# First full version of a hand-synchronised graph-attention kernel with residual layernorm: resident split-float32r keys and values, a pipelined preparation phase and a two-tile software pipeline over five engines

A Trainium2 kernel in raw Bass, reviewed for correctness before it was run.

## The reference

~~~python
import numpy as np
import jax
import jax.numpy as jnp
def _softmax(x, axis=-1):
    return jax.nn.softmax(x, axis=axis)
def _gelu(x):
    return jax.nn.gelu(x, approximate=True)
def _silu(x):
    return jax.nn.silu(x)
def _sigmoid(x):
    return jax.nn.sigmoid(x)
def _layernorm(x, axis=-1, eps=1e-05):
    m = jnp.mean(x, axis=axis, keepdims=True)
    v = jnp.var(x, axis=axis, keepdims=True)
    return (x - m) / jnp.sqrt(v + eps)
def _scatter_add(tgt, idx, src, axis=0):
    return tgt.at[idx].add(src)
def _segment_sum(src, seg, n):
    return jax.ops.segment_sum(src, seg, n)
kernel_name = 'mk_adj_resnorm_d1_adj_r2_15dd5a'
def setup_inputs(seed: int=0):
    np.random.seed(seed)
    _w = jnp.asarray
    def _rec_inputs():
        import jax
        import jax.numpy as jnp
        _gk = jax.random.key(seed)
        x = -1.394e-06 + 0.9999 * jax.random.normal(jax.random.fold_in(_gk, 1), (4096, 256), jnp.float32)
        _a = jax.random.bernoulli(jax.random.fold_in(_gk, 2), 0.00390625, (4096, 4096))
        _a = jnp.logical_or(_a, jnp.swapaxes(_a, -1, -2))
        _a = jnp.logical_or(_a, jnp.eye(4096, dtype=bool))
        adj = _a
        return (x, adj)
    x, adj = _rec_inputs()
    def _L0_gnn_setup():
        import jax, jax.numpy as jnp
        import numpy as np
        import math
        N = 4096
        D_IN = 256
        LOCAL_D = 256
        GLOBAL_D = 256
        key = jax.random.key(seed)
        ks = jax.random.split(key, 16)
        s = 1.0 / math.sqrt(D_IN)
        adj = jax.random.bernoulli(ks[0], 0.01, (N, N))
        adj = adj | jnp.eye(N, dtype=bool)
        return {'adj_matrix': adj, 'x': jax.random.normal(ks[1], (N, D_IN), jnp.float32), 'masked_x': jax.random.normal(ks[2], (N, D_IN), jnp.float32), 'Wlq': jax.random.normal(ks[3], (D_IN, LOCAL_D), jnp.float32) * s, 'Wlk': jax.random.normal(ks[4], (D_IN, LOCAL_D), jnp.float32) * s, 'Wlv': jax.random.normal(ks[5], (D_IN, D_IN), jnp.float32) * s, 'blv': jax.random.normal(ks[6], (D_IN,), jnp.float32) * 0.01, 'Wgq': jax.random.normal(ks[7], (D_IN, GLOBAL_D), jnp.float32) * s, 'Wgk': jax.random.normal(ks[8], (D_IN, GLOBAL_D), jnp.float32) * s, 'Wgv': jax.random.normal(ks[9], (D_IN, D_IN), jnp.float32) * s, 'bgv': jax.random.normal(ks[10], (D_IN,), jnp.float32) * 0.01, 'Wes': jax.random.normal(ks[11], (D_IN, 1), jnp.float32) * s, 'Wev': jax.random.normal(ks[12], (D_IN, D_IN), jnp.float32) * s, 'bev': jax.random.normal(ks[13], (D_IN,), jnp.float32) * 0.01}
    _L0_gnn_all = _L0_gnn_setup()
    _L0_gnn_in = {k: v for k, v in _L0_gnn_all.items() if k in ('masked_x', 'Wlq', 'Wlk', 'Wlv', 'blv', 'Wgq', 'Wgk', 'Wgv', 'bgv', 'Wes', 'Wev', 'bev')}
    del _L0_gnn_all
    return {'x': x, 'adj': adj, 'L0_gnn_masked_x': _L0_gnn_in['masked_x'], 'L0_gnn_Wlq': _L0_gnn_in['Wlq'], 'L0_gnn_Wlk': _L0_gnn_in['Wlk'], 'L0_gnn_Wlv': _L0_gnn_in['Wlv'], 'L0_gnn_blv': _L0_gnn_in['blv'], 'L0_gnn_Wgq': _L0_gnn_in['Wgq'], 'L0_gnn_Wgk': _L0_gnn_in['Wgk'], 'L0_gnn_Wgv': _L0_gnn_in['Wgv'], 'L0_gnn_bgv': _L0_gnn_in['bgv'], 'L0_gnn_Wes': _L0_gnn_in['Wes'], 'L0_gnn_Wev': _L0_gnn_in['Wev'], 'L0_gnn_bev': _L0_gnn_in['bev']}
def reference(x, adj, L0_gnn_masked_x, L0_gnn_Wlq, L0_gnn_Wlk, L0_gnn_Wlv, L0_gnn_blv, L0_gnn_Wgq, L0_gnn_Wgk, L0_gnn_Wgv, L0_gnn_bgv, L0_gnn_Wes, L0_gnn_Wev, L0_gnn_bev):
    import jax
    import jax.numpy as jnp
    def _L0_gnn_ref(adj_matrix, x, masked_x, Wlq, Wlk, Wlv, blv, Wgq, Wgk, Wgv, bgv, Wes, Wev, bev):
        import jax, jax.numpy as jnp
        import numpy as np
        import math
        N = 4096
        D_IN = 256
        LOCAL_D = 256
        GLOBAL_D = 256
        scale = 1.0 / math.sqrt(D_IN)
        x_bar = jnp.mean(x, axis=0, keepdims=True)
        lQ = masked_x @ Wlq
        lK = x @ Wlk
        lV = x @ Wlv + blv
        gQ = masked_x @ Wgq
        gK = x_bar @ Wgk
        gV = x_bar @ Wgv + bgv
        es = masked_x @ Wes
        eV = masked_x @ Wev + bev
        local_scores = lQ @ lK.T * scale
        local_scores = jnp.where(adj_matrix, local_scores, jnp.float32(-1000000000.0))
        global_scores = gQ @ gK.T * scale
        max_score = jnp.maximum(jnp.max(local_scores, axis=1, keepdims=True), jnp.maximum(global_scores, es))
        le = jnp.exp(local_scores - max_score)
        ge = jnp.exp(global_scores - max_score)
        ee = jnp.exp(es - max_score)
        denom = jnp.sum(le, axis=-1, keepdims=True) + ge + ee
        res = le / denom @ lV + ge / denom * gV + ee / denom * eV
        x_recon = jnp.maximum(res, masked_x)
        return x_recon
    x = _layernorm(x + _L0_gnn_ref(adj, x, L0_gnn_masked_x, L0_gnn_Wlq, L0_gnn_Wlk, L0_gnn_Wlv, L0_gnn_blv, L0_gnn_Wgq, L0_gnn_Wgk, L0_gnn_Wgv, L0_gnn_bgv, L0_gnn_Wes, L0_gnn_Wev, L0_gnn_bev), axis=-1)
    return x
_drawn_inputs = setup_inputs
def setup_inputs(seed=0):
    import zlib
    import numpy as np
    out = dict(_drawn_inputs(seed))
    spreads = {}
    factors = {'L0_gnn_blv': 8.0,
     'L0_gnn_Wgq': 64.0,
     'L0_gnn_Wgk': 64.0,
     'L0_gnn_Wgv': 64.0,
     'L0_gnn_bgv': 64.0,
     'L0_gnn_Wes': 2.816,
     'L0_gnn_bev': 41.158}
    for name, (base, spread) in spreads.items():
        noise = np.random.default_rng([zlib.crc32(name.encode()), seed]).standard_normal(out[name].shape)
        drawn = base * np.exp(spread * noise) if base else spread * noise
        out[name] = jnp.asarray(drawn.astype(out[name].dtype))
    for name, factor in factors.items():
        out[name] = (out[name] * factor).astype(out[name].dtype)
    return out
~~~

## The kernel

A first version; none has passed the check yet.

The kernel folds Wlq and Wlk into one matrix, keeps x transposed and the values resident in SBUF as float32r high and low halves, and streams 32 row tiles of masked softmax, value mixing, residual and layernorm. A preparation phase transposes x in eight blocks of 512 keys and projects the values, with PE, ScalarE and VectorE working on alternating buffers and PSUM banks. The main phase overlaps scores, mask, exponentials, weight transposes, value matmuls and row finishing across neighbouring tiles. All ordering is done with explicit counting semaphores, and several counts are shifted by one so that no wait value is negative.

~~~python
from contextlib import ExitStack
import concourse.bass as bass
from concourse import mybir
from concourse.alu_op_type import AluOpType as ALU
F32 = mybir.dt.float32
F32R = mybir.dt.float32r
U8 = mybir.dt.uint8
ACT = mybir.ActivationFunctionType
AX_X = mybir.AxisListType.X
P = 128
N = 4096
D = 256
C = D // P
TILES = N // P
PAIRS = TILES // 2
KEYS = 512
BLOCKS = N // KEYS
SUB = KEYS // P
PIECES = 4
PIECE = N // PIECES
SCALE = D ** -0.5
MASKED = 1.0e9
LOWEST = -3.0e38
EPS = 1.0e-5
ROWS_DONE = 10
S_BANK, T_BANK, O_BANK, Q_BANK, E_BANK = 0, 2, 4, 6, 7
def back(i, par, n):
    return i - (n + 1 - par) // 2, (par - n) % 2
def exists(i):
    return not isinstance(i, int) or 0 <= i < PAIRS
def at_least(engine, semaphore, value):
    if not isinstance(value, int) or value > 0:
        engine.wait_ge(semaphore, value)
def gnn_resnorm(nc, x, adj, masked_x, wlq, wlk, wlv, blv, wgq, wgk, wgv, bgv, wes, wev, bev, out):
    with ExitStack() as ctx:
        def sb(name, shape, dt, where=ctx):
            return where.enter_context(nc.sbuf_tensor(name, shape, dt))
        def sem(name):
            return ctx.enter_context(nc.semaphore(name))
        xt_hi = sb("xt_hi", [P, C, N], F32R)
        xt_lo = sb("xt_lo", [P, C, N], F32R)
        val = sb("val", [P, N // P, 2 * D], F32R)
        ident = sb("ident", [P, P], F32)
        a_hi = sb("a_hi", [P, C, D], F32R)
        a_lo = sb("a_lo", [P, C, D], F32R)
        we_hi = sb("we_hi", [P, C, D + 2], F32R)
        we_lo = sb("we_lo", [P, C, D + 2], F32R)
        bias_pick = sb("bias_pick", [P, P], F32R)
        bias_e = sb("bias_e", [P, D + 2], F32R)
        gv = sb("gv", [P, D], F32)
        minus_half = sb("minus_half", [P, 1], F32)
        adj_in = [sb("adj_in0", [P, N], U8)]
        m_in = sb("m_in", [P, 2, D], F32)
        mt_hi = sb("mt_hi", [P, C, 2 * P], F32R)
        mt_lo = sb("mt_lo", [P, C, 2 * P], F32R)
        qt_hi = [sb(f"qt_hi{k}", [P, C, P], F32R) for k in range(2)]
        qt_lo = [sb(f"qt_lo{k}", [P, C, P], F32R) for k in range(2)]
        prep = ExitStack()
        raw = {k: sb(f"raw_{k}", [P, C, D], F32, prep) for k in ("wlq", "wlk", "wgq", "wgk", "wgv")}
        wq_t = sb("wq_t", [P, C, D], F32, prep)
        wk_t = sb("wk_t", [P, C, D], F32, prep)
        x_in = [sb(f"x_in{k}", [P, SUB, D], F32, prep) for k in range(2)]
        xs_hi = [sb(f"xs_hi{k}", [P, C, KEYS], F32R, prep) for k in range(2)]
        xs_lo = [sb(f"xs_lo{k}", [P, C, KEYS], F32R, prep) for k in range(2)]
        raw["wlv"] = sb("raw_wlv", [P, C, D], F32, prep)
        raw["we"] = sb("raw_we", [P, C, D + 2], F32, prep)
        wv_hi = sb("wv_hi", [P, C, D], F32R, prep)
        wv_lo = sb("wv_lo", [P, C, D], F32R, prep)
        raw_bias = sb("raw_bias", [P, 2, D], F32, prep)
        low_bias = sb("low_bias", [P, 2, D], F32R, prep)
        bias_v = sb("bias_v", [P, D], F32R, prep)
        bgv_all = sb("bgv_all", [P, D], F32, prep)
        xsum = sb("xsum", [P, C, BLOCKS], F32, prep)
        xtot = sb("xtot", [P, C], F32, prep)
        xmean = sb("xmean", [P, C, P], F32, prep)
        gk = sb("gk", [P, C], F32, prep)
        prep.close()
        score = [sb(f"score{k}", [P, N], F32) for k in range(2)]
        adj_in.append(sb("adj_in1", [P, N], U8))
        pt_hi = [sb(f"pt_hi{k}", [P, KEYS], F32R) for k in range(2)]
        pt_lo = [sb(f"pt_lo{k}", [P, KEYS], F32R) for k in range(2)]
        fin_in = [sb(f"fin_in{k}", [P, 2, D], F32) for k in range(2)]
        ev = [sb(f"ev{k}", [P, D + 2 + BLOCKS], F32) for k in range(2)]
        neg_max = [sb(f"neg_max{k}", [P, 1], F32) for k in range(2)]
        parts = [sb(f"parts{k}", [P, PIECES + 2], F32) for k in range(2)]
        den = sb("den", [P, 1], F32)
        rden = sb("rden", [P, 1], F32)
        acc = sb("acc", [P, D], F32)
        stats = sb("stats", [P, 6], F32)
        mean_var = sb("mean_var", [P, 2], F32)
        var_eps = sb("var_eps", [P, 1], F32)
        rstd = sb("rstd", [P, 1], F32)
        y = [sb(f"y{k}", [P, D], F32) for k in range(2)]
        ps = ctx.enter_context(nc.psum_tensor("ps", [P, 8, KEYS], F32))
        consts_ready = sem("consts_ready")
        wl_loaded = sem("wl_loaded")
        wv_loaded = sem("wv_loaded")
        wg_loaded = sem("wg_loaded")
        x_loaded = [sem(f"x_loaded{k}") for k in range(2)]
        prep_pe = sem("prep_pe")
        prep_dve = sem("prep_dve")
        xt_ready = sem("xt_ready")
        xs_hi_ready = sem("xs_hi_ready")
        xs_ready = sem("xs_ready")
        v_ready = sem("v_ready")
        v_hi_ready = sem("v_hi_ready")
        v_split = sem("v_split")
        x_stored = sem("x_stored")
        adj_loaded = [sem(f"adj_loaded{k}") for k in range(2)]
        m_loaded = sem("m_loaded")
        fin_loaded = [sem(f"fin_loaded{k}") for k in range(2)]
        out_stored = [sem(f"out_stored{k}") for k in range(2)]
        bias_ready = sem("bias_ready")
        s_ready = sem("s_ready")
        s_masked = sem("s_masked")
        max_ready = sem("max_ready")
        exp_ready = sem("exp_ready")
        ge_ready = sem("ge_ready")
        t_ready = sem("t_ready")
        pt_hi_ready = sem("pt_hi_ready")
        pt_ready = sem("pt_ready")
        pv_done = sem("pv_done")
        mt_ready = sem("mt_ready")
        mt_hi_ready = sem("mt_hi_ready")
        mt_split = sem("mt_split")
        q_ready = sem("q_ready")
        qt_hi_ready = sem("qt_hi_ready")
        qt_split = sem("qt_split")
        e_ready = sem("e_ready")
        e_copied = sem("e_copied")
        row_step = sem("row_step")
        var_ready = sem("var_ready")
        rstd_ready = sem("rstd_ready")
        block = ctx.enter_context(nc.Block())
        x_blocks = x.rearrange("(b a p) d -> b p a d", a=SUB, p=P)
        m_pairs = masked_x.rearrange("(i a p) d -> i p a d", a=2, p=P)
        m_tiles = masked_x.rearrange("(t p) d -> t p d", p=P)
        x_tiles = x.rearrange("(t p) d -> t p d", p=P)
        adj_tiles = adj.rearrange("(t p) n -> t p n", p=P)
        out_tiles = out.rearrange("(t p) d -> t p d", p=P)
        def rows_by_chunk(w):
            return w.rearrange("(r p) n -> p r n", p=P)
        def one_row(b):
            return b.rearrange("(a n) -> a n", a=1)
        @block.sync
        def _(sp):
            def load_x(b, par, i):
                sp.dma_start(x_in[par][:], x_blocks[b]).then_inc(x_loaded[par], 16)
            sp.dma_start(raw["wlq"][:], rows_by_chunk(wlq)).then_inc(wl_loaded, 16)
            sp.dma_start(raw["wlk"][:], rows_by_chunk(wlk)).then_inc(wl_loaded, 16)
            sp.dma_start(m_in[:], m_pairs[0]).then_inc(m_loaded, 16)
            load_x(0, 0, 0)
            sp.dma_start(raw["wlv"][:], rows_by_chunk(wlv)).then_inc(wv_loaded, 16)
            sp.wait_ge(consts_ready, 1)
            for row in (0, 32):
                sp.dma_start(raw_bias[row:row + 1, 0, :], one_row(blv)).then_inc(wv_loaded, 16)
                sp.dma_start(raw_bias[row:row + 1, 1, :], one_row(bev)).then_inc(wv_loaded, 16)
            load_x(1, 1, 0)
            for name, w in (("wgq", wgq), ("wgk", wgk), ("wgv", wgv)):
                sp.dma_start(raw[name][:], rows_by_chunk(w)).then_inc(wg_loaded, 16)
            sp.dma_start(raw["we"][:, :, 0:D], rows_by_chunk(wev)).then_inc(wg_loaded, 16)
            with nc.allow_non_contiguous_dma(reason="one column"):
                sp.dma_start(raw["we"][:, :, D + 1:D + 2], rows_by_chunk(wes)).then_inc(wg_loaded, 16)
            sp.dma_start(bgv_all[:], one_row(bgv).to_broadcast([P, D])).then_inc(wg_loaded, 16)
            with sp.Fori(0, BLOCKS // 2 - 1) as i:
                for par in range(2):
                    sp.wait_ge(xt_ready, 2 * i + par + 1)
                    load_x(2 * i + par + 2, par, i)
            sp.dma_start(adj_in[0][:], adj_tiles[0]).then_inc(adj_loaded[0], 16)
            sp.wait_ge(prep_pe, PREP_PE)
            sp.wait_ge(prep_dve, PREP_DVE)
            sp.dma_start(adj_in[1][:], adj_tiles[1]).then_inc(adj_loaded[1], 16)
            def tile(i, par):
                t = 2 * i + par
                if exists(i + 1):
                    at_least(sp, bias_ready, PIECES * (t + 1))
                    sp.dma_start(adj_in[par][:], adj_tiles[t + 2]).then_inc(adj_loaded[par], 16)
                    if par == 0:
                        sp.wait_ge(mt_ready, i + 1)
                        sp.dma_start(m_in[:], m_pairs[i + 1]).then_inc(m_loaded, 16)
                if exists(i):
                    if not isinstance(i, int) or i > 0:
                        sp.wait_ge(row_step, ROWS_DONE * (t - 2) + 7)
                    sp.dma_start(fin_in[par][:, 0, :], m_tiles[t]).then_inc(fin_loaded[par], 16)
                    sp.dma_start(fin_in[par][:, 1, :], x_tiles[t]).then_inc(fin_loaded[par], 16)
                if exists(i - 1):
                    sp.wait_ge(row_step, ROWS_DONE * (t - 1))
                    sp.dma_start(out_tiles[t - 2], y[par][:]).then_inc(out_stored[par], 16)
            for i in range(1):
                tile(i, 0)
                tile(i, 1)
            with sp.Fori(1, PAIRS - 1) as i:
                tile(i, 0)
                tile(i, 1)
            for i in (PAIRS - 1, PAIRS):
                tile(i, 0)
                tile(i, 1)
            for par in range(2):
                sp.wait_ge(out_stored[par], 16 * PAIRS)
        @block.gpsimd
        def _(gp):
            gp.memset(raw_bias[:], 0.0).then_inc(consts_ready, 1)
            gp.memset(ident[:], 0.0).then_inc(consts_ready, 1)
            gp.wait_ge(consts_ready, 2)
            gp.affine_select(out=ident[:], in_=ident[:], compare_op=ALU.not_equal, fill=1.0, base=0,
                             pattern=[[-1, P]], channel_multiplier=1).then_inc(consts_ready, 1)
            gp.memset(bias_pick[:].bitcast(F32), 0.0).then_inc(consts_ready, 1)
            gp.memset(bias_v[:].bitcast(F32), 0.0).then_inc(consts_ready, 1)
            gp.memset(bias_e[:].bitcast(F32), 0.0).then_inc(consts_ready, 1)
            gp.memset(minus_half[:], -0.5).then_inc(consts_ready, 1)
            gp.wait_ge(consts_ready, 7)
            for row in (0, 32):
                gp.memset(bias_pick[row:row + 1, :].bitcast(F32), 1.0).then_inc(consts_ready, 1)
            def bias(i, par, piece):
                t = 2 * i + par
                if piece == 0:
                    gp.wait_ge(adj_loaded[par], 16 * (i + 1))
                cols = slice(piece * PIECE, (piece + 1) * PIECE)
                if not isinstance(i, int) or i > 0:
                    gp.wait_ge(t_ready, BLOCKS * (t - 2) + (piece + 1) * BLOCKS // PIECES)
                elif piece == 0 and par == 0:
                    gp.wait_ge(prep_dve, PREP_DVE)
                    gp.wait_ge(prep_pe, PREP_PE)
                gp.tensor_scalar(score[par][:, cols], adj_in[par][:, cols], -1.0, MASKED,
                                 ALU.add, ALU.mult).then_inc(bias_ready, 1)
            def inverse_deviation(i, par):
                t = 2 * i + par
                gp.wait_ge(row_step, ROWS_DONE * t + 9)
                gp.tensor_scalar(var_eps[:], mean_var[:, 1:2], EPS, 1.0, ALU.add,
                                 ALU.mult).then_inc(var_ready, 1)
                gp.wait_ge(var_ready, t + 1)
                gp.tensor_tensor(rstd[:], var_eps[:], minus_half[:], ALU.pow).then_inc(rstd_ready, 1)
            def tile(i, par):
                ni, npar = back(i, par, -1)
                fi, fpar = back(i, par, 2)
                if exists(ni):
                    bias(ni, npar, 0)
                    bias(ni, npar, 1)
                if exists(fi):
                    inverse_deviation(fi, fpar)
                if exists(ni):
                    bias(ni, npar, 2)
                    bias(ni, npar, 3)
            for piece in range(PIECES):
                bias(0, 0, piece)
            tile(0, 0)
            tile(0, 1)
            with gp.Fori(1, PAIRS - 1) as i:
                tile(i, 0)
                tile(i, 1)
            for i in (PAIRS - 1, PAIRS):
                tile(i, 0)
                tile(i, 1)
        @block.tensor
        def _(pe):
            def three_passes(o, w_hi, w_lo, m_hi, m_lo, start, stop):
                pe.matmul(o, w_hi, m_hi, start=start, stop=False, skip_group_check=True)
                pe.matmul(o, w_hi, m_lo, start=False, stop=False, skip_group_check=True)
                return pe.matmul(o, w_lo, m_hi, start=False, stop=stop, skip_group_check=True)
            def transpose_weight(w, bank):
                for cc in range(C):
                    for r in range(C):
                        last = pe.transpose(ps[:, bank, cc * D + r * P:cc * D + (r + 1) * P],
                                            w[:, r, cc * P:(cc + 1) * P], ident[:])
                return last
            def transpose_masked_x(i):
                pe.wait_ge(m_loaded, 16 * (i + 1))
                if not isinstance(i, int) or i > 0:
                    pe.wait_ge(e_copied, 2 * i)
                for cc in range(C):
                    for a in range(2):
                        last = pe.transpose(ps[:, E_BANK, cc * D + a * P:cc * D + (a + 1) * P],
                                            m_in[:, a, cc * P:(cc + 1) * P], ident[:])
                last.then_inc(mt_ready, 1)
            def queries(i):
                pe.wait_ge(mt_split, i + 1)
                if not isinstance(i, int) or i > 0:
                    pe.wait_ge(qt_split, 2 * i)
                for oc in range(C):
                    for cc in range(C):
                        cols = slice(oc * P, (oc + 1) * P)
                        last = three_passes(ps[:, Q_BANK, oc * D:(oc + 1) * D], a_hi[:, cc, cols],
                                            a_lo[:, cc, cols], mt_hi[:, cc, :], mt_lo[:, cc, :],
                                            cc == 0, cc == C - 1)
                last.then_inc(q_ready, 1)
            pe.wait_ge(consts_ready, 9)
            pe.wait_ge(wl_loaded, 32)
            transpose_weight(raw["wlq"], 0)
            transpose_weight(raw["wlk"], 1).then_inc(prep_pe, 1)
            transpose_masked_x(0)
            pe.wait_ge(prep_dve, DVE_WT)
            for r in range(C):
                for cc in range(C):
                    last = pe.matmul(ps[:, 2, r * D:(r + 1) * D], wq_t[:, cc, r * P:(r + 1) * P],
                                     wk_t[:, cc, :], start=(cc == 0), stop=(cc == C - 1))
            last.then_inc(prep_pe, 1)
            pe.wait_ge(prep_dve, DVE_A)
            queries(0)
            def x_transpose(b, par, i):
                pe.wait_ge(x_loaded[par], 16 * (i + 1))
                pe.wait_ge(xs_ready, b)
                for cc in range(C):
                    for a in range(SUB):
                        last = pe.transpose(ps[:, 2 * par + cc, a * P:(a + 1) * P],
                                            x_in[par][:, a, cc * P:(cc + 1) * P], ident[:])
                last.then_inc(xt_ready, 1)
            def values(b, par):
                pe.wait_ge(xs_ready, b + 2)
                pe.wait_ge(v_split, b)
                for a in range(SUB):
                    o = ps[:, O_BANK + 2 * par + a // 2, (a % 2) * D:(a % 2 + 1) * D]
                    rows = slice(a * P, (a + 1) * P)
                    for cc in range(C):
                        three_passes(o, xs_hi[par][:, cc, rows], xs_lo[par][:, cc, rows],
                                     wv_hi[:, cc, :], wv_lo[:, cc, :], cc == 0, False)
                    last = pe.matmul(o, bias_pick[:], bias_v[:], start=False, stop=True,
                                     skip_group_check=True)
                last.then_inc(v_ready, 1)
            pe.wait_ge(prep_dve, DVE_WV)
            pe.wait_ge(qt_split, 2)
            x_transpose(0, 0, 0)
            with pe.Fori(0, BLOCKS // 2 - 1) as i:
                x_transpose(2 * i + 1, 1, i)
                values(2 * i, 0)
                x_transpose(2 * i + 2, 0, i + 1)
                values(2 * i + 1, 1)
            x_transpose(BLOCKS - 1, 1, BLOCKS // 2 - 1)
            values(BLOCKS - 2, 0)
            values(BLOCKS - 1, 1)
            pe.wait_ge(wg_loaded, 16 * 6)
            pe.wait_ge(v_split, BLOCKS + 1)
            transpose_weight(raw["wgq"], 2).then_inc(prep_pe, 1)
            pe.wait_ge(prep_dve, DVE_MEAN)
            for oc in range(C):
                for cc in range(C):
                    pe.matmul(ps[:, 4, oc:oc + 1], raw["wgk"][:, cc, oc * P:(oc + 1) * P],
                              xmean[:, cc, 0:1], start=(cc == 0), stop=(cc == C - 1))
            for cc in range(C):
                last = pe.matmul(ps[:, 5, 0:D], xmean[:, cc, :], raw["wgv"][:, cc, :],
                                 start=(cc == 0), stop=(cc == C - 1))
            last.then_inc(prep_pe, 1)
            pe.wait_ge(prep_dve, DVE_GK)
            for oc in range(C):
                for cc in range(C):
                    last = pe.matmul(ps[:, 6, oc:oc + 1], wq_t[:, cc, oc * P:(oc + 1) * P],
                                     gk[:, cc:cc + 1], start=(cc == 0), stop=(cc == C - 1))
            last.then_inc(prep_pe, 1)
            pe.wait_ge(prep_dve, PREP_DVE)
            def scores(i, par, j):
                s = 2 * BLOCKS * i + BLOCKS * par + j
                if j == 0:
                    pe.wait_ge(qt_split, 2 * i + par + 1)
                at_least(pe, s_masked, s - 1)
                for cc in range(C):
                    keys = slice(j * KEYS, (j + 1) * KEYS)
                    last = three_passes(ps[:, S_BANK + j % 2, :], qt_hi[par][:, cc, :],
                                        qt_lo[par][:, cc, :], xt_hi[:, cc, keys],
                                        xt_lo[:, cc, keys], cc == 0, cc == C - 1)
                last.then_inc(s_ready, 1)
            def transpose_weights(i, par, g):
                u = 2 * BLOCKS * i + BLOCKS * par + g
                if g % 2 == 0:
                    pe.wait_ge(exp_ready, PIECES * (2 * i + par) + g * PIECES // BLOCKS + 1)
                at_least(pe, pt_ready, u - 1)
                for k in range(SUB):
                    last = pe.transpose(ps[:, T_BANK + g % 2, k * P:(k + 1) * P],
                                        score[par][:, g * KEYS + k * P:g * KEYS + (k + 1) * P],
                                        ident[:])
                last.then_inc(t_ready, 1)
            def weigh_values(i, par, g):
                u = 2 * BLOCKS * i + BLOCKS * par + g
                pe.wait_ge(pt_ready, u + 1)
                if g == 0:
                    at_least(pe, row_step, ROWS_DONE * (2 * i + par - 2) + 4)
                for k in range(SUB):
                    chunk = g * SUB + k
                    w = slice(k * P, (k + 1) * P)
                    pe.matmul(ps[:, O_BANK + par, :], pt_hi[g % 2][:, w], val[:, chunk, :],
                              start=(chunk == 0), stop=False, skip_group_check=True)
                    last = pe.matmul(ps[:, O_BANK + par, 0:D], pt_lo[g % 2][:, w], val[:, chunk, 0:D],
                                     start=False, stop=(chunk == N // P - 1), skip_group_check=True)
                last.then_inc(pv_done, 1)
            def self_values(i, par):
                pe.wait_ge(mt_split, i + 1)
                at_least(pe, e_copied, 2 * i + par)
                rows = slice(par * P, (par + 1) * P)
                o = ps[:, E_BANK, 0:D + 2]
                for cc in range(C):
                    three_passes(o, mt_hi[:, cc, rows], mt_lo[:, cc, rows], we_hi[:, cc, :],
                                 we_lo[:, cc, :], cc == 0, False)
                pe.matmul(o, bias_pick[:], bias_e[:], start=False, stop=True,
                          skip_group_check=True).then_inc(e_ready, 1)
            def slot(i, par, j):
                if exists(i):
                    scores(i, par, j)
                ti, tpar = back(i, par, 1 if j >= 1 else 2)
                if exists(ti):
                    transpose_weights(ti, tpar, (j - 1) % BLOCKS)
                vi, vpar = back(i, par, 1 if j >= 2 else 2)
                if exists(vi):
                    weigh_values(vi, vpar, (j - 2) % BLOCKS)
                if j == 4 and exists(i):
                    self_values(i, par)
                if par == 1 and exists(i) and exists(i + 1):
                    if j == 5:
                        transpose_masked_x(i + 1)
                    if j == 6:
                        queries(i + 1)
            def pair(i):
                for par in range(2):
                    for j in range(BLOCKS):
                        slot(i, par, j)
            pair(0)
            with pe.Fori(1, PAIRS - 1) as i:
                pair(i)
            pair(PAIRS - 1)
            pair(PAIRS)
        @block.scalar
        def _(act):
            def x_hi(b, par):
                act.wait_ge(xt_ready, b + 1)
                act.wait_ge(v_ready, b)
                for cc in range(C):
                    act.activation(xs_hi[par][:, cc, :], ps[:, 2 * par + cc, :], ACT.Copy,
                                   accum_out=xsum[:, cc, bass.ds(b, 1)])
                act.activation(xt_hi[:, :, bass.ds(b * KEYS, KEYS)], ps[:, 2 * par:2 * par + 2, :],
                               ACT.Copy).then_inc(xs_hi_ready, 1)
            def v_hi(b, par):
                act.wait_ge(v_ready, b + 2)
                act.activation(val[:, bass.ds(b * SUB, SUB), 0:D],
                               ps[:, O_BANK + 2 * par:O_BANK + 2 * par + 2, :].rearrange(
                                   "p b (a n) -> p (b a) n", a=2),
                               ACT.Copy).then_inc(v_hi_ready, 1)
            act.wait_ge(consts_ready, 9)
            x_hi(0, 0)
            with act.Fori(0, BLOCKS // 2 - 1) as i:
                x_hi(2 * i + 1, 1)
                v_hi(2 * i, 0)
                x_hi(2 * i + 2, 0)
                v_hi(2 * i + 1, 1)
            x_hi(BLOCKS - 1, 1)
            v_hi(BLOCKS - 2, 0)
            v_hi(BLOCKS - 1, 1)
            def exps(i, par, piece):
                t = 2 * i + par
                if piece == 0:
                    act.wait_ge(max_ready, t + 1)
                    if not isinstance(i, int) or i > 0:
                        act.wait_ge(row_step, ROWS_DONE * (t - 2) + 5)
                    act.activation(parts[par][:, PIECES:PIECES + 2], ev[par][:, D:D + 2], ACT.Exp,
                                   bias=neg_max[par][:]).then_inc(ge_ready, 1)
                cols = slice(piece * PIECE, (piece + 1) * PIECE)
                act.activation(score[par][:, cols], score[par][:, cols], ACT.Exp,
                               bias=neg_max[par][:],
                               accum_out=parts[par][:, piece:piece + 1]).then_inc(exp_ready, 1)
            def weights_hi(i, par, g):
                u = 2 * BLOCKS * i + BLOCKS * par + g
                act.wait_ge(t_ready, u + 1)
                at_least(act, pv_done, u - 1)
                act.activation(pt_hi[g % 2][:], ps[:, T_BANK + g % 2, :],
                               ACT.Copy).then_inc(pt_hi_ready, 1)
            def copy_self_values(i, par):
                t = 2 * i + par
                act.wait_ge(e_ready, t + 1)
                at_least(act, row_step, ROWS_DONE * (t - 2) + 5)
                act.activation(ev[par][:, 0:D + 2], ps[:, E_BANK, 0:D + 2],
                               ACT.Copy).then_inc(e_copied, 1)
            def slot(i, par, j):
                pi, ppar = back(i, par, 1)
                if j < PIECES and exists(pi):
                    exps(pi, ppar, j)
                ti, tpar = back(i, par, 1 if j >= 1 else 2)
                if exists(ti):
                    weights_hi(ti, tpar, (j - 1) % BLOCKS)
                if j == 4 and exists(i):
                    copy_self_values(i, par)
            def pair(i):
                for par in range(2):
                    for j in range(BLOCKS):
                        slot(i, par, j)
            act.wait_ge(prep_dve, PREP_DVE)
            pair(0)
            with act.Fori(1, PAIRS - 1) as i:
                pair(i)
            pair(PAIRS - 1)
            pair(PAIRS)
        @block.vector
        def _(dve):
            def split_masked_x(i):
                both = ps[:, E_BANK, :].rearrange("p (c n) -> p c n", c=C)
                dve.wait_ge(mt_ready, i + 1)
                if not isinstance(i, int) or i > 0:
                    dve.wait_ge(e_ready, 2 * i)
                dve.tensor_copy(mt_hi[:], both).then_inc(mt_hi_ready, 1)
                dve.wait_ge(mt_hi_ready, i + 1)
                dve.tensor_tensor(mt_lo[:], both, mt_hi[:].bitcast(F32),
                                  ALU.subtract).then_inc(mt_split, 1)
            def split_queries(i, par):
                t = 2 * i + par
                mine = ps[:, Q_BANK, :].rearrange("p (c n) -> p c n", c=C)[:, :, par * P:(par + 1) * P]
                dve.wait_ge(q_ready, i + 1)
                if not isinstance(i, int) or i > 0:
                    dve.wait_ge(s_ready, BLOCKS * (t - 1))
                dve.tensor_copy(qt_hi[par][:], mine).then_inc(qt_hi_ready, 1)
                dve.wait_ge(qt_hi_ready, t + 1)
                dve.tensor_tensor(qt_lo[par][:], mine, qt_hi[par][:].bitcast(F32),
                                  ALU.subtract).then_inc(qt_split, 1)
            steps = [0]
            def step(ins):
                steps[0] += 1
                ins.then_inc(prep_dve, 1)
                dve.wait_ge(prep_dve, steps[0])
            def at(mark):
                assert steps[0] == mark, (steps[0], mark)
            two = "p (c n) -> p c n"
            dve.wait_ge(prep_pe, 1)
            step(dve.tensor_copy(wq_t[:], ps[:, 0, :].rearrange(two, c=C)))
            step(dve.tensor_copy(wk_t[:], ps[:, 1, :].rearrange(two, c=C)))
            at(DVE_WT)
            split_masked_x(0)
            dve.wait_ge(prep_pe, 2)
            a_psum = ps[:, 2, :].rearrange(two, c=C)
            step(dve.tensor_scalar(a_hi[:], a_psum, SCALE, None, ALU.mult))
            step(dve.scalar_tensor_tensor(a_lo[:], a_psum, SCALE, a_hi[:].bitcast(F32), ALU.mult,
                                          ALU.subtract))
            at(DVE_A)
            dve.wait_ge(wv_loaded, 16 * 5)
            step(dve.tensor_copy(wv_hi[:], raw["wlv"][:]))
            step(dve.tensor_tensor(wv_lo[:], raw["wlv"][:], wv_hi[:].bitcast(F32), ALU.subtract))
            dve.wait_ge(consts_ready, 9)
            step(dve.tensor_copy(low_bias[32:33, :, :], raw_bias[32:33, :, :]))
            for n, b in ((0, bias_v), (1, bias_e)):
                step(dve.tensor_copy(b[0:1, 0:D], raw_bias[0:1, n, :]))
                step(dve.tensor_tensor(b[32:33, 0:D], raw_bias[32:33, n, :],
                                       low_bias[32:33, n, :].bitcast(F32), ALU.subtract))
            at(DVE_WV)
            split_queries(0, 0)
            split_queries(0, 1)
            dve.memset(xtot[:], 0.0).then_inc(xs_ready, 1)
            dve.memset(gk[:], 0.0).then_inc(v_split, 1)
            def x_lo(b, par):
                dve.wait_ge(xs_hi_ready, b + 1)
                dve.wait_ge(x_stored, b - 1 + 1)
                dve.tensor_tensor(xs_lo[par][:], ps[:, 2 * par:2 * par + 2, :],
                                  xs_hi[par][:].bitcast(F32), ALU.subtract).then_inc(xs_ready, 1)
            def x_store(b, par):
                dve.wait_ge(xs_ready, b + 2)
                dve.tensor_copy(xt_lo[:, :, bass.ds(b * KEYS, KEYS)],
                                xs_lo[par][:].bitcast(F32)).then_inc(x_stored, 1)
            def v_lo(b, par):
                dve.wait_ge(v_hi_ready, b + 1)
                chunks = bass.ds(b * SUB, SUB)
                dve.tensor_tensor(val[:, chunks, D:2 * D],
                                  ps[:, O_BANK + 2 * par:O_BANK + 2 * par + 2, :].rearrange(
                                      "p b (a n) -> p (b a) n", a=2),
                                  val[:, chunks, 0:D].bitcast(F32), ALU.subtract).then_inc(v_split, 1)
            x_lo(0, 0)
            x_store(0, 0)
            with dve.Fori(0, BLOCKS // 2 - 1) as i:
                x_lo(2 * i + 1, 1)
                x_store(2 * i + 1, 1)
                v_lo(2 * i, 0)
                x_lo(2 * i + 2, 0)
                x_store(2 * i + 2, 0)
                v_lo(2 * i + 1, 1)
            x_lo(BLOCKS - 1, 1)
            x_store(BLOCKS - 1, 1)
            v_lo(BLOCKS - 2, 0)
            v_lo(BLOCKS - 1, 1)
            step(dve.tensor_reduce(xtot[:], xsum[:], AX_X, ALU.add))
            for cc in range(C):
                step(dve.tensor_scalar(xmean[:, cc, :], xtot[:, cc:cc + 1].to_broadcast([P, P]),
                                       1.0 / N, None, ALU.mult))
            at(DVE_MEAN)
            dve.wait_ge(prep_pe, 3)
            step(dve.tensor_copy(wq_t[:], ps[:, 2, :].rearrange(two, c=C)))
            dve.wait_ge(prep_pe, 4)
            step(dve.tensor_copy(gk[:], ps[:, 4, 0:C]))
            at(DVE_GK)
            step(dve.tensor_tensor(gv[:], ps[:, 5, 0:D], bgv_all[:], ALU.add))
            for cc in range(C):
                dve.wait_ge(wg_loaded, 16 * 6)
            dve.wait_ge(prep_pe, 5)
            step(dve.tensor_scalar(raw["we"][:, :, D:D + 1], ps[:, 6, 0:C].rearrange(
                "p (c n) -> p c n", n=1), SCALE, None, ALU.mult))
            step(dve.tensor_copy(we_hi[:], raw["we"][:]))
            step(dve.tensor_tensor(we_lo[:], raw["we"][:], we_hi[:].bitcast(F32), ALU.subtract))
            at(PREP_DVE)
            def mask_scores(i, par, j):
                s = 2 * BLOCKS * i + BLOCKS * par + j
                dve.wait_ge(s_ready, s + 1)
                if j % 2 == 0:
                    dve.wait_ge(bias_ready, PIECES * (2 * i + par) + j * PIECES // BLOCKS + 1)
                mine = score[par][:, j * KEYS:(j + 1) * KEYS]
                dve.tensor_tensor_reduce(mine, ps[:, S_BANK + j % 2, :], mine, 1.0, LOWEST, ALU.add,
                                         ALU.max, ev[par][:, D + 2 + j:D + 3 + j]).then_inc(s_masked, 1)
            def row_max(i, par):
                t = 2 * i + par
                dve.wait_ge(s_masked, BLOCKS * (t + 1))
                dve.wait_ge(e_copied, t + 1)
                dve.tensor_reduce(neg_max[par][:], ev[par][:, D:], AX_X, ALU.max,
                                  negate=True).then_inc(max_ready, 1)
            def weights_lo(i, par, g):
                u = 2 * BLOCKS * i + BLOCKS * par + g
                dve.wait_ge(pt_hi_ready, u + 1)
                dve.tensor_tensor(pt_lo[g % 2][:], ps[:, T_BANK + g % 2, :],
                                  pt_hi[g % 2][:].bitcast(F32), ALU.subtract).then_inc(pt_ready, 1)
            def finish(i, par, j):
                t = 2 * i + par
                base = ROWS_DONE * t
                o = ps[:, O_BANK + par, :]
                m_row, x_row = fin_in[par][:, 0, :], fin_in[par][:, 1, :]
                if j == 2:
                    dve.wait_ge(exp_ready, PIECES * (t + 1))
                    dve.tensor_reduce(den[:], parts[par][:], AX_X, ALU.add).then_inc(row_step, 1)
                    dve.wait_ge(row_step, base + 1)
                    dve.reciprocal(rden[:], den[:]).then_inc(row_step, 1)
                    dve.wait_ge(pv_done, BLOCKS * (t + 1))
                    dve.scalar_tensor_tensor(acc[:], gv[:], parts[par][:, PIECES:PIECES + 1],
                                             o[:, 0:D], ALU.mult, ALU.add).then_inc(row_step, 1)
                    dve.wait_ge(row_step, base + 3)
                    dve.tensor_tensor(acc[:], o[:, D:2 * D], acc[:], ALU.add).then_inc(row_step, 1)
                if j == 3:
                    dve.wait_ge(row_step, base + 4)
                    dve.scalar_tensor_tensor(acc[:], ev[par][:, 0:D], parts[par][:, PIECES + 1:PIECES + 2],
                                             acc[:], ALU.mult, ALU.add).then_inc(row_step, 1)
                    dve.wait_ge(row_step, base + 5)
                    dve.wait_ge(fin_loaded[par], 32 * (i + 1))
                    dve.scalar_tensor_tensor(acc[:], acc[:], rden[:], m_row, ALU.mult,
                                             ALU.max).then_inc(row_step, 1)
                    dve.wait_ge(row_step, base + 6)
                    dve.tensor_tensor(acc[:], acc[:], x_row, ALU.add).then_inc(row_step, 1)
                if j == 4:
                    dve.wait_ge(row_step, base + 7)
                    dve.bn_stats(stats[:], acc[:]).then_inc(row_step, 1)
                    dve.wait_ge(row_step, base + 8)
                    dve.bn_aggr(mean_var[:], stats[:]).then_inc(row_step, 1)
                if j == 6:
                    dve.wait_ge(rstd_ready, t + 1)
                    at_least(dve, out_stored[par], 16 * i)
                    dve.tensor_scalar(y[par][:], acc[:], mean_var[:, 0:1], rstd[:], ALU.subtract,
                                      ALU.mult).then_inc(row_step, 1)
            def slot(i, par, j):
                if par == 1 and exists(i) and exists(i + 1):
                    if j == 6:
                        split_masked_x(i + 1)
                    if j == 7:
                        split_queries(i + 1, 0)
                if par == 0 and exists(i) and j == 1 and not (isinstance(i, int) and i == 0):
                    split_queries(i, 1)
                if exists(i):
                    mask_scores(i, par, j)
                    if j == BLOCKS - 1:
                        row_max(i, par)
                ti, tpar = back(i, par, 1 if j >= 1 else 2)
                if exists(ti):
                    weights_lo(ti, tpar, (j - 1) % BLOCKS)
                fi, fpar = back(i, par, 2)
                if exists(fi):
                    finish(fi, fpar, j)
            def pair(i):
                for par in range(2):
                    for j in range(BLOCKS):
                        slot(i, par, j)
            pair(0)
            with dve.Fori(1, PAIRS - 1) as i:
                pair(i)
            pair(PAIRS - 1)
            pair(PAIRS)
DVE_WT = 2
DVE_A = 4
DVE_WV = 11
DVE_MEAN = 14
DVE_GK = 16
PREP_DVE = 20
PREP_PE = 5
_INS = ['x', 'adj', 'L0_gnn_masked_x', 'L0_gnn_Wlq', 'L0_gnn_Wlk', 'L0_gnn_Wlv', 'L0_gnn_blv',
        'L0_gnn_Wgq', 'L0_gnn_Wgk', 'L0_gnn_Wgv', 'L0_gnn_bgv', 'L0_gnn_Wes', 'L0_gnn_Wev', 'L0_gnn_bev']
def kernel(**inputs):
    import numpy as _np
    import concourse.bacc as _bacc
    from concourse import mybir as _mybir
    from concourse.bass_utils import run_bass_kernel_spmd as _run
    nc = _bacc.Bacc("TRN2", target_bir_lowering=False, num_devices=1)
    arrays, args = {}, []
    for name in _INS:
        a = _np.ascontiguousarray(inputs[name])
        if a.dtype == _np.bool_:
            a = a.view(_np.uint8)
        arrays[f"in_{name}_dram"] = a
        args.append(nc.dram_tensor(f"in_{name}_dram", a.shape, _mybir.dt.from_np(a.dtype), kind="ExternalInput").ap())
    o = nc.dram_tensor("out_0_dram", (N, D), F32, kind="ExternalOutput").ap()
    gnn_resnorm(nc, *args, o)
    r = _run(nc, [arrays], core_ids=[0])
    return r.results[0]["out_0_dram"]
~~~

## The check

The check is the build for the chip, then a run in the instruction-level simulator with its race detector on. The run must end, and the outputs must be finite and agree with the reference within bounds. The ways it can end:

A. it passes
B. a data race: two accesses to the same memory (SBUF, PSUM or DRAM) that nothing orders, a PSUM bank conflict among them
C. a semaphore race: a wait that different increments can meet, or an increment or clear that is not ordered with a wait and can change what the wait sees
D. deadlock or hang: instructions wait on each other for ever, whether the build finds the cycle, the simulator stops, or the run times out
E. NaN or inf turns up in an output or on the way
F. wrong values: finite, but they differ from the reference by more than the check allows
G. a read of memory that was never written or still holds another tile's data, or an access out of bounds
H. the build refuses the kernel: no space, an operand or instruction that the hardware rules do not allow, or a check of the builder such as low-precision accumulation
I. the chip stops the program with an error

## The review, before the run

**Preparation counts (highest risk).** Besides `x_stored`, three semaphores in the x/value loop are used with a shift of one.
- `xs_ready` gets its extra increment from `dve.memset(xtot[:], 0.0).then_inc(xs_ready, 1)`. The waits `b`, `b + 2` and `b + 2` in `x_transpose`, `values` and `x_store` match that.
- `v_split` gets its extra increment from `dve.memset(gk[:], 0.0).then_inc(v_split, 1)`. The wait `b` in `values` and the final `BLOCKS + 1` match.
- `v_ready` is waited on in the same shifted way: `act.wait_ge(v_ready, b)` in `x_hi` and `act.wait_ge(v_ready, b + 2)` in `v_hi`. Its only increment is `last.then_inc(v_ready, 1)` in `values`. No engine supplies an initial one.

With real numbers, `values(b)` brings `v_ready` to b+1, so `v_hi(b)` waits for `values(b+1)`.
- Early trips survive this. `v_hi(0)` needs 2; `values(1)` needs only `xs_ready` 3 and `v_split` 1, so it runs.
- `v_hi(5)` needs 7 and gets it from `values(6)`, whose `v_split` wait of 6 is met by `v_lo(4)`.
- `values(7)` needs `v_split` 7, met by `v_lo(5)`; `v_ready` becomes 8 and `v_hi(6)` passes.
- `v_hi(BLOCKS - 1, 1)` needs 9. PE calls `values` 3×2+2 = 8 times, so 9 is never reached.

ScalarE stops there. VectorE's `v_lo(7)` waits for `v_hi_ready` 8, and PE stops at `pe.wait_ge(v_split, BLOCKS + 1)`. GpSimd and SP then stop on `PREP_DVE` and `PREP_PE`. The missing increment makes waits stricter, so it opens no race before the stop.

**Other preparation hazards.**
- `x_in` is reloaded only after `xt_ready`, so the transpose that read it is finished.
- `xs_hi` and `xs_lo` are rewritten only after the earlier `values`. ScalarE waits on `v_ready` directly, and VectorE inherits that through `xs_hi_ready`.
- Banks 6 and 7 are free for `values(1)` because PE waits `qt_split` 2.
- The `prep_dve` marks 2, 4, 11, 14, 16 and 20 agree with the step counts. `prep_pe` reaches 5.
- `bias_pick`, `bias_v` and `bias_e` are zeroed before rows 0 and 32 are written, so no uninitialised row enters the bias matmul.

**SBUF.** Persistent tensors take about 153 KiB. Either overlay adds about 53 KiB, about 206 KiB in all, plus small padding. The Trainium skill's SBUF page gives about 208 KiB usable, so it is tight but fits. The first writers of the overlay wait for `PREP_DVE`, and SP and GpSimd also for `PREP_PE`.

**PSUM.** Each `start` clears the written-bits of the whole bank, as the skill's PSUM page states. Groups sharing a bank in `queries` and `values` run one after another, and each `weigh_values` tile has its own bank. S, T, Q and E banks are handed over by `s_masked`, `pt_ready`, `qt_split` and `e_copied`.

**Main phase.** `row_step` gets ten increments per tile. `pt_hi` is protected by `pv_done` ≥ u−1. `score` is refilled after the matching `t_ready` count. `adj_in`, `fin_in`, `m_in` and `y` each have at most one reload in flight. The slot order of GpSimd's `inverse_deviation` against VectorE's `finish` has no cycle. These are sound but are never reached.

**Numerics.** A = Wlq·Wlkᵀ is transposed correctly, the mask adds 0 or −1e9, and the row maximum includes the global and self scores. The bias high and low rows sum properly. No NaN source was found.

**Build.** Dynamic slices, float32r outputs, bitcast memsets and `tensor_tensor_reduce` could be refused. Nothing visible shows that they are.

The place that deserves the least trust is `v_hi`'s wait on `v_ready`, because it asks for a ninth increment from eight calls.

Chances: A 3%, B 3%, C 3%, D 81%, E 1%, F 2%, G 1%, H 5%, I 1%.
Forecast: D.

## The result

The version deadlocked.

~~~text
DeadlockException: Deadlock detected!
simulate(): machine quiescent with 45 timeline(s) still parked — deadlock:
  core 0 I-1925: parked on SemWait { wait: SyncWait { sync_type: semaphore, id: 111, ant_name: Some("v_ready"), wait_mode: sem_ge_imm, wait_value: Some(9), wait_reg: None }, receive_overhead_ns: 8 }
  core 0 I-1927: parked on DeviceAcquire { device: Engine { engine: Activation, component: WAIT_STAGE }, role: OTHER, parts: DeviceParts { mask: 65535, mode: 0 } }
  core 0 I-218: parked on SemWait { wait: SyncWait { sync_type: semaphore, id: 107, ant_name: Some("prep_dve"), wait_mode: sem_ge_imm, wait_value: Some(20), wait_reg: None }, receive_overhead_ns: 8 }
  core 0 I-2331: parked on SemWait { wait: SyncWait { sync_type: semaphore, id: 112, ant_name: Some("v_hi_ready"), wait_mode: sem_ge_imm, wait_value: Some(8), wait_reg: None }, receive_overhead_ns: 7 }
  core 0 I-2332: parked on DeviceAcquire { device: Engine { engine: DVE, component: WAIT_STAGE }, role: OTHER, parts: DeviceParts { mask: 65535, mode: 0 } }
  core 0 I-2334: parked on DeviceAcquire { device: Engine { engine: DVE, component: WAIT_STAGE }, role: OTHER, parts: DeviceParts { mask: 65535, mode: 0 } }
  core 0 I-2336: parked on DeviceAcquire { device: Engine { engine: DVE, component: WAIT_STAGE }, role: OTHER, parts: DeviceParts { mask: 65535, mode: 0 } }
  core 0 I-2338: parked on DeviceAcquire { device: Engine { engine: DVE, component: WAIT_STAGE }, role: OTHER, parts: DeviceParts { mask: 65535, mode: 0 } }
  core 0 I-570: parked on DeviceAcquire { device: Engine { engine: PE, component: WAIT_STAGE }, role: OTHER, parts: DeviceParts { mask: 65535, mode: 0 } }
  core 0 I-570: parked on SemWait { wait: SyncWait { sync_type: semaphore, id: 113, ant_name: Some("v_split"), wait_mode: sem_ge_imm, wait_value: Some(9), wait_reg: None }, receive_overhead_ns: 29 }
  core 0 I-571: parked on DeviceAcquire { device: Engine { engine: PE, component: WAIT_STAGE }, role: OTHER, parts: DeviceParts { mask: 65535, mode: 0 } }
  core 0 I-572: parked on DeviceAcquire { device: Engine { engine: PE, component: WAIT_STAGE }, role: OTHER, parts: DeviceParts { mask: 65535, mode: 0 } }
  core 0 I-573: parked on DeviceAcquire { device: Engine { engine: PE, component: WAIT_STAGE }, role: OTHER, parts: DeviceParts { mask: 65535, mode: 0 } }
  core 0 I-575: parked on DeviceAcquire { device: Engine { engine: PE, component: WAIT_STAGE }, role: OTHER, parts: DeviceParts { mask: 65535, mode: 0 } }
[cut]
~~~

## The repair

A later version passed the same check. Against the failing version:

~~~diff
--- before.py
+++ after.py
@@ -22,7 +22,6 @@
 MASKED = 1.0e9
 LOWEST = -3.0e38
 EPS = 1.0e-5
-ROWS_DONE = 10
 S_BANK, T_BANK, O_BANK, Q_BANK, E_BANK = 0, 2, 4, 6, 7
 def back(i, par, n):
     return i - (n + 1 - par) // 2, (par - n) % 2
@@ -31,6 +30,8 @@
 def at_least(engine, semaphore, value):
     if not isinstance(value, int) or value > 0:
         engine.wait_ge(semaphore, value)
+def keep_apart(engine):
+    engine.nop(nofuse=True)
 def gnn_resnorm(nc, x, adj, masked_x, wlq, wlk, wlv, blv, wgq, wgk, wgv, bgv, wes, wev, bev, out):
     with ExitStack() as ctx:
         def sb(name, shape, dt, where=ctx):
@@ -128,7 +129,16 @@
         qt_split = sem("qt_split")
         e_ready = sem("e_ready")
         e_copied = sem("e_copied")
-        row_step = sem("row_step")
+        den_ready = sem("den_ready")
+        rden_ready = sem("rden_ready")
+        gv_added = sem("gv_added")
+        o_used = sem("o_used")
+        ev_used = sem("ev_used")
+        res_ready = sem("res_ready")
+        fin_used = sem("fin_used")
+        stats_ready = sem("stats_ready")
+        mean_ready = sem("mean_ready")
+        y_ready = sem("y_ready")
         var_ready = sem("var_ready")
         rstd_ready = sem("rstd_ready")
         block = ctx.enter_context(nc.Block())
@@ -179,12 +189,11 @@
                         sp.wait_ge(mt_ready, i + 1)
                         sp.dma_start(m_in[:], m_pairs[i + 1]).then_inc(m_loaded, 16)
                 if exists(i):
-                    if not isinstance(i, int) or i > 0:
-                        sp.wait_ge(row_step, ROWS_DONE * (t - 2) + 7)
+                    at_least(sp, fin_used, t - 1)
                     sp.dma_start(fin_in[par][:, 0, :], m_tiles[t]).then_inc(fin_loaded[par], 16)
                     sp.dma_start(fin_in[par][:, 1, :], x_tiles[t]).then_inc(fin_loaded[par], 16)
                 if exists(i - 1):
-                    sp.wait_ge(row_step, ROWS_DONE * (t - 1))
+                    sp.wait_ge(y_ready, t - 1)
                     sp.dma_start(out_tiles[t - 2], y[par][:]).then_inc(out_stored[par], 16)
             for i in range(1):
                 tile(i, 0)
@@ -221,11 +230,13 @@
                 elif piece == 0 and par == 0:
                     gp.wait_ge(prep_dve, PREP_DVE)
                     gp.wait_ge(prep_pe, PREP_PE)
+                keep_apart(gp)
                 gp.tensor_scalar(score[par][:, cols], adj_in[par][:, cols], -1.0, MASKED,
                                  ALU.add, ALU.mult).then_inc(bias_ready, 1)
             def inverse_deviation(i, par):
                 t = 2 * i + par
-                gp.wait_ge(row_step, ROWS_DONE * t + 9)
+                gp.wait_ge(mean_ready, t + 1)
+                keep_apart(gp)
                 gp.tensor_scalar(var_eps[:], mean_var[:, 1:2], EPS, 1.0, ALU.add,
                                  ALU.mult).then_inc(var_ready, 1)
                 gp.wait_ge(var_ready, t + 1)
@@ -298,14 +309,14 @@
             queries(0)
             def x_transpose(b, par, i):
                 pe.wait_ge(x_loaded[par], 16 * (i + 1))
-                pe.wait_ge(xs_ready, b)
+                at_least(pe, xs_ready, b - 1)
                 for cc in range(C):
                     for a in range(SUB):
                         last = pe.transpose(ps[:, 2 * par + cc, a * P:(a + 1) * P],
                                             x_in[par][:, a, cc * P:(cc + 1) * P], ident[:])
                 last.then_inc(xt_ready, 1)
             def values(b, par):
-                pe.wait_ge(xs_ready, b + 2)
+                pe.wait_ge(xs_ready, b + 1)
                 pe.wait_ge(v_split, b)
                 for a in range(SUB):
                     o = ps[:, O_BANK + 2 * par + a // 2, (a % 2) * D:(a % 2 + 1) * D]
@@ -371,7 +382,7 @@
                 u = 2 * BLOCKS * i + BLOCKS * par + g
                 pe.wait_ge(pt_ready, u + 1)
                 if g == 0:
-                    at_least(pe, row_step, ROWS_DONE * (2 * i + par - 2) + 4)
+                    at_least(pe, o_used, 2 * i + par - 1)
                 for k in range(SUB):
                     chunk = g * SUB + k
                     w = slice(k * P, (k + 1) * P)
@@ -419,14 +430,14 @@
         def _(act):
             def x_hi(b, par):
                 act.wait_ge(xt_ready, b + 1)
-                act.wait_ge(v_ready, b)
+                at_least(act, v_ready, b - 1)
                 for cc in range(C):
                     act.activation(xs_hi[par][:, cc, :], ps[:, 2 * par + cc, :], ACT.Copy,
                                    accum_out=xsum[:, cc, bass.ds(b, 1)])
                 act.activation(xt_hi[:, :, bass.ds(b * KEYS, KEYS)], ps[:, 2 * par:2 * par + 2, :],
                                ACT.Copy).then_inc(xs_hi_ready, 1)
             def v_hi(b, par):
-                act.wait_ge(v_ready, b + 2)
+                act.wait_ge(v_ready, b + 1)
                 act.activation(val[:, bass.ds(b * SUB, SUB), 0:D],
                                ps[:, O_BANK + 2 * par:O_BANK + 2 * par + 2, :].rearrange(
                                    "p b (a n) -> p (b a) n", a=2),
@@ -445,8 +456,7 @@
                 t = 2 * i + par
                 if piece == 0:
                     act.wait_ge(max_ready, t + 1)
-                    if not isinstance(i, int) or i > 0:
-                        act.wait_ge(row_step, ROWS_DONE * (t - 2) + 5)
+                    at_least(act, ev_used, t - 1)
                     act.activation(parts[par][:, PIECES:PIECES + 2], ev[par][:, D:D + 2], ACT.Exp,
                                    bias=neg_max[par][:]).then_inc(ge_ready, 1)
                 cols = slice(piece * PIECE, (piece + 1) * PIECE)
@@ -462,7 +472,7 @@
             def copy_self_values(i, par):
                 t = 2 * i + par
                 act.wait_ge(e_ready, t + 1)
-                at_least(act, row_step, ROWS_DONE * (t - 2) + 5)
+                at_least(act, ev_used, t - 1)
                 act.activation(ev[par][:, 0:D + 2], ps[:, E_BANK, 0:D + 2],
                                ACT.Copy).then_inc(e_copied, 1)
             def slot(i, par, j):
@@ -536,15 +546,14 @@
             at(DVE_WV)
             split_queries(0, 0)
             split_queries(0, 1)
-            dve.memset(xtot[:], 0.0).then_inc(xs_ready, 1)
             dve.memset(gk[:], 0.0).then_inc(v_split, 1)
             def x_lo(b, par):
                 dve.wait_ge(xs_hi_ready, b + 1)
-                dve.wait_ge(x_stored, b - 1 + 1)
+                at_least(dve, x_stored, b - 1)
                 dve.tensor_tensor(xs_lo[par][:], ps[:, 2 * par:2 * par + 2, :],
                                   xs_hi[par][:].bitcast(F32), ALU.subtract).then_inc(xs_ready, 1)
             def x_store(b, par):
-                dve.wait_ge(xs_ready, b + 2)
+                dve.wait_ge(xs_ready, b + 1)
                 dve.tensor_copy(xt_lo[:, :, bass.ds(b * KEYS, KEYS)],
                                 xs_lo[par][:].bitcast(F32)).then_inc(x_stored, 1)
             def v_lo(b, par):
@@ -591,6 +600,7 @@
                 dve.wait_ge(s_ready, s + 1)
                 if j % 2 == 0:
                     dve.wait_ge(bias_ready, PIECES * (2 * i + par) + j * PIECES // BLOCKS + 1)
+                keep_apart(dve)
                 mine = score[par][:, j * KEYS:(j + 1) * KEYS]
                 dve.tensor_tensor_reduce(mine, ps[:, S_BANK + j % 2, :], mine, 1.0, LOWEST, ALU.add,
                                          ALU.max, ev[par][:, D + 2 + j:D + 3 + j]).then_inc(s_masked, 1)
@@ -607,39 +617,40 @@
                                   pt_hi[g % 2][:].bitcast(F32), ALU.subtract).then_inc(pt_ready, 1)
             def finish(i, par, j):
                 t = 2 * i + par
-                base = ROWS_DONE * t
                 o = ps[:, O_BANK + par, :]
                 m_row, x_row = fin_in[par][:, 0, :], fin_in[par][:, 1, :]
                 if j == 2:
                     dve.wait_ge(exp_ready, PIECES * (t + 1))
-                    dve.tensor_reduce(den[:], parts[par][:], AX_X, ALU.add).then_inc(row_step, 1)
-                    dve.wait_ge(row_step, base + 1)
-                    dve.reciprocal(rden[:], den[:]).then_inc(row_step, 1)
+                    dve.tensor_reduce(den[:], parts[par][:], AX_X, ALU.add).then_inc(den_ready, 1)
+                    dve.wait_ge(den_ready, t + 1)
+                    dve.reciprocal(rden[:], den[:]).then_inc(rden_ready, 1)
                     dve.wait_ge(pv_done, BLOCKS * (t + 1))
                     dve.scalar_tensor_tensor(acc[:], gv[:], parts[par][:, PIECES:PIECES + 1],
-                                             o[:, 0:D], ALU.mult, ALU.add).then_inc(row_step, 1)
-                    dve.wait_ge(row_step, base + 3)
-                    dve.tensor_tensor(acc[:], o[:, D:2 * D], acc[:], ALU.add).then_inc(row_step, 1)
+                                             o[:, 0:D], ALU.mult, ALU.add).then_inc(gv_added, 1)
+                    dve.wait_ge(gv_added, t + 1)
+                    dve.tensor_tensor(acc[:], o[:, D:2 * D], acc[:], ALU.add).then_inc(o_used, 1)
                 if j == 3:
-                    dve.wait_ge(row_step, base + 4)
+                    dve.wait_ge(o_used, t + 1)
                     dve.scalar_tensor_tensor(acc[:], ev[par][:, 0:D], parts[par][:, PIECES + 1:PIECES + 2],
-                                             acc[:], ALU.mult, ALU.add).then_inc(row_step, 1)
-                    dve.wait_ge(row_step, base + 5)
+                                             acc[:], ALU.mult, ALU.add).then_inc(ev_used, 1)
+                    dve.wait_ge(ev_used, t + 1)
+                    dve.wait_ge(rden_ready, t + 1)
                     dve.wait_ge(fin_loaded[par], 32 * (i + 1))
                     dve.scalar_tensor_tensor(acc[:], acc[:], rden[:], m_row, ALU.mult,
-                                             ALU.max).then_inc(row_step, 1)
-                    dve.wait_ge(row_step, base + 6)
-                    dve.tensor_tensor(acc[:], acc[:], x_row, ALU.add).then_inc(row_step, 1)
+                                             ALU.max).then_inc(res_ready, 1)
+                    dve.wait_ge(res_ready, t + 1)
+                    dve.tensor_tensor(acc[:], acc[:], x_row, ALU.add).then_inc(fin_used, 1)
                 if j == 4:
-                    dve.wait_ge(row_step, base + 7)
-                    dve.bn_stats(stats[:], acc[:]).then_inc(row_step, 1)
-                    dve.wait_ge(row_step, base + 8)
-                    dve.bn_aggr(mean_var[:], stats[:]).then_inc(row_step, 1)
+                    dve.wait_ge(fin_used, t + 1)
+                    dve.bn_stats(stats[:], acc[:]).then_inc(stats_ready, 1)
+                    dve.wait_ge(stats_ready, t + 1)
+                    keep_apart(dve)
+                    dve.bn_aggr(mean_var[:], stats[:]).then_inc(mean_ready, 1)
                 if j == 6:
                     dve.wait_ge(rstd_ready, t + 1)
                     at_least(dve, out_stored[par], 16 * i)
                     dve.tensor_scalar(y[par][:], acc[:], mean_var[:, 0:1], rstd[:], ALU.subtract,
-                                      ALU.mult).then_inc(row_step, 1)
+                                      ALU.mult).then_inc(y_ready, 1)
             def slot(i, par, j):
                 if par == 1 and exists(i) and exists(i + 1):
                     if j == 6:
~~~

## Which parts matter

Each of these was run through the same check:

- only the part of the repair at lines 539 to 547 (from `dve.memset(xtot[:], 0.0).then_inc(xs_ready, 1)`) of the failing version: deadlocked, as before
- the repair without its part at lines 539 to 547 (from `dve.memset(xtot[:], 0.0).then_inc(xs_ready, 1)`) of the failing version: failed with a data race ("RaceCondition: Single-core race (core 0) / WRITE(xs_hi0) without proper synchronization with prior op READ(xs_hi0) which is PE instruction #46, but this WRITE is only synchronized with PE instructions through #36. / Prior Instruction I-432 :  PE Matmult out=[dt.float32@ps_set+2048:[[4096, 128], [1, 256]]] in=[dt.float32r@wv_lo_set:[[512, 128], [1, 256]], dt.float32r@xs_hi0_set:[[1024, 128], [1, 128]]] start_tensor_calc=False stop_tensor_calc=False tile_size=(128, 128) tile_position=(0, 0) ")

## Why

**The fault.** `v_ready` is waited on in a count shifted by one, and nothing supplies the shift. ScalarE waits with `act.wait_ge(v_ready, b + 2)` in `v_hi` and `act.wait_ge(v_ready, b)` in `x_hi`. The only increment is `last.then_inc(v_ready, 1)` in PE's `values`. The neighbouring shifted counts of `xs_ready` and `v_split` do have a head start: `dve.memset(xtot[:], 0.0).then_inc(xs_ready, 1)` and `dve.memset(gk[:], 0.0).then_inc(v_split, 1)`.

**The arithmetic.** PE calls `values` twice in each of three loop trips and twice after the loop, so `v_ready` ends at 8. Until then `v_hi(b)` is merely one block late: it passes when `values(b+1)` has finished. `v_hi(6)` needs 8 and gets it. `v_hi(BLOCKS - 1, 1)`, the last call of ScalarE's preparation, needs 9. The tool prints this wait: `v_ready`, `wait_value: Some(9)`.

**Who waits for whom.** In PE's code all eight `values` calls stand before `pe.wait_ge(v_split, BLOCKS + 1)`. No later instruction raises `v_ready`, so this is an unreachable count and not a cycle. ScalarE stops before raising `v_hi_ready` for the eighth time. VectorE's `v_lo(7)` parks on `v_hi_ready` 8. `v_split` stays at 8, the memset plus seven `v_lo` calls, so PE parks on 9. VectorE never brings `prep_dve` to 20, which is the other printed wait.

**What cures it.** The repair's `act.wait_ge(v_ready, b + 1)` in `v_hi` asks for exactly the `values(b)` whose bank is read, and 8 is reachable. `at_least(act, v_ready, b - 1)` in `x_hi` removes the same shift: it waits for `values(b-2)`, the last reader of that `xs_hi` buffer. This is a cure, because the waits now name the real dependencies. By reading, `x_hi`'s old `b` was only one block stricter and could be met. The smallest repair of this stall is therefore `b + 1` in `v_hi` alone (not run).

**The part at lines 539 to 547.** It removes the head start of `xs_ready`, lowers `x_store` to `b + 1` and loosens the `x_stored` wait.
- Alone, it deadlocked. By reading, it would stall even earlier: `values(0)` still waits for `xs_ready` 2, which now needs `x_lo(1)`, which needs `x_hi(1)`, which waits for `v_ready` 1 from `values(0)`. That run's message is not printed.
- Without it, the rest raced. PE's `values` then waits for `b + 1`, and the kept memset alone satisfies that for `values(0)`. PE can read `xs_hi0` before `x_hi(0)` writes it. The message fits. Twenty-eight PE transposes and matmuls precede `x_transpose(0)`, which ends at the 36th. Eight more belong to `x_transpose(1)`, and the pass of `values(0)` with `wv_lo` is the second after them, the 46th.

So this part and PE's lower `xs_ready` waits must change together. Neither belongs to the `v_ready` fault: the original `xs_ready` counts balanced.

**The rest of the repair.** Splitting `row_step` into ten semaphores and adding the `keep_apart` nops touch code after the stop. They cannot lift the wait for 9. Whether the check needs them once preparation ends is not settled, since no run isolates them.

## On a chip

Yes, it would hang on a chip: ScalarE would wait for a ninth increment that no instruction issues, and the engines behind it would stop too. This rests on the code's counts and on the Trainium skill's "Debugging Trainium Hangs" page, which lists unsatisfiable semaphore waits among the causes of kernel hangs.

## The review in hindsight

The review was right. The deciding step was to set three shifted semaphores side by side, find the head start of `xs_ready` and `v_split`, and find none for `v_ready`. It then carried the count to the end instead of stopping at the early trips, which run: "`v_hi(BLOCKS - 1, 1)` needs 9. PE calls `values` 3×2+2 = 8 times, so 9 is never reached." Its prediction of `v_hi_ready` 8 and of PE's wait on `v_split` matches the printed message.

One statement went further than the evidence. The main phase was called "sound", but the run never reached it, and the passing version replaces `row_step` and adds nops there. No run shows whether those changes were needed, so that verdict is untested rather than refuted.

## What to carry to other kernels

When wait values are shifted so that none is negative, find the extra increment for every semaphore treated that way, one by one. Then compare the largest wait value with the total number of increments over all trips and the calls after the loop: a missing head start can pass every early trip and stop only the last. When the shift is removed, change the head start and every wait on that semaphore together; keeping the head start while lowering PE's waits gave a data race here.
